# A change to a kernel

A Trainium2 kernel in raw Bass. Each change is traced through the code before it is run; then its result is given, and at the end why.

## The inputs

From the reference program:

~~~python
kernel_name = 'mk_conv_preact_d1_conv_nchw64_r2_933e22'
~~~

The reference program's inputs, by name, type and shape:

~~~text
x: float32 [4, 32, 128, 128]
L0_conv_qw: float32 [32, 32, 3, 3]
L0_conv_qb: float32 [32]
L0_conv_kw: float32 [32, 32, 3, 3]
L0_conv_kb: float32 [32]
L0_conv_vw: float32 [32, 32, 3, 3]
L0_conv_vb: float32 [32]
L0_conv_gq: float32 [128]
L0_conv_bq: float32 [128]
L0_conv_gk: float32 [128]
L0_conv_bk: float32 [128]
L0_conv_gv: float32 [128]
L0_conv_bv: float32 [128]
L0_conv_bias_table: float32 [225, 8]
L0_conv_proj_w: float32 [128, 128]
L0_conv_proj_b: float32 [128]
L0_conv_c1w: float32 [32, 32, 3, 3]
L0_conv_c1b: float32 [32]
L0_conv_c2w: float32 [32, 32, 3, 3]
L0_conv_c2b: float32 [32]
~~~

## The kernel

This version passes the check below. Parts that the changes do not touch are left out, as marked.

~~~python
from contextlib import ExitStack
import numpy as np
import concourse.bass as bass
from concourse import mybir
F32 = mybir.dt.float32
F16 = mybir.dt.float16
BF16 = mybir.dt.bfloat16
ALU = mybir.AluOpType
ACT = mybir.ActivationFunctionType
AX = mybir.AxisListType
RMAX = bass.bass_isa.ReduceOp.max
P = 128
B, C, IMG = 4, 32, 128
WIN = 16
TS = WIN // 2
TOK = TS * TS
E = 4 * C
HEADS = 8
HD = E // HEADS
HP = HEADS // 2
NROW = IMG // WIN
NWIN = IMG // WIN
PAIRS = NROW * NWIN // 2
G = IMG // 2
NT = G * G
HROWS = WIN + 2
HWIN = HROWS * TS
QKV = 3 * E
VW = 2 * HD + 1
GN_EPS = 1e-5
LN_EPS = 1e-5
SCALE = (C // HEADS) ** -0.5
XN_UP = 64.0
W_TOP = 16.0
QK_TOP = 8192.0
F16_TOP = 60000.0
LN_BOUND = float(E) ** 0.5
GN_BOUND = float(IMG)
GQ, BQ, GK, BK, GV, BV, PB, C1B, EVEN, ODD, C2B = range(11)
NVEC = 11
T1R = 5
T1N = (G + 1) // T1R
# ... lines 43 to 49 stand in the diff
        def psum(name, shape, dt=F32):
            return ctx.enter_context(nc.psum_tensor(name, shape, dt))
        def sem(name):
            return ctx.enter_context(nc.semaphore(name))
# ... lines 54 to 56 left out
        pt_ps = psum("pt_ps", [P, HP, P])
        o_ps = psum("o_ps", [P, HP, 2, VW])
        ox_ps = psum("ox_ps", [P, 512])
# ... lines 60 to 67 stand in the diff
        w_hi = sb("w_hi", [P, 4, QKV], F16)
        w_lo = sb("w_lo", [P, 4, QKV], F16)
        bst = sb("bst", [P, QKV])
        b_parts = sb("b_parts", [P, QKV], BF16)
        b_tmp = sb("b_tmp", [P, QKV], BF16)
        biasS = sb("biasS", [P, 2, HP * TOK])
        projw = sb("projw", [P, P])
        projg = sb("projg", [P, P])
        w1s = sb("w1s", [P, 4, P])
        w2s = sb("w2s", [P, 4, P])
        w1_hi = sb("w1_hi", [P, 4, P], F16)
        w1_lo = sb("w1_lo", [P, 4, P], F16)
        w2_hi = sb("w2_hi", [P, 4, P], F16)
        w2_lo = sb("w2_lo", [P, 4, P], F16)
        A_VEC, A_PROJ, A_C1, A_C2 = 3, 11, 12, 13
        amax = sb("amax", [P, 14])
        amax_all = sb("amax_all", [P, 14])
        vb = sb("vb", [P, 2])
        bound = sb("bound", [P, 2])
        up = sb("up", [P, 2])
        wtop = sb("wtop", [P, 2])
        w_up = sb("w_up", [P, 2])
# ... lines 90 to 93 left out
        cw = sb("cw", [P, 3])
        sw = sb("sw", [P, 3])
        eps_y = sb("eps_y", [P, 3])
        cqk = sb("cqk", [P, 4])
        qk_aff = sb("qk_aff", [P, 4])
        s_inv = sb("s_inv", [P, 1])
        neg_half = sb("neg_half", [P, 4])
        pbias = sb("pbias", [P, 1])
        wait_slot = sb("wait_slot", [P, 1])
        wait_exp = sb("wait_exp", [P, 1])
# ... lines 104 to 111 stand in the diff
        hst = [sb(f"hst{i}", [P, T1R, G + 1]) for i in range(6)]
# ... lines 113 to 116 left out
        xs = [sb(f"xs{i}", [P, NWIN, HWIN]) for i in range(2)]
        xnf = [sb(f"xnf{i}", [P, NWIN, HWIN]) for i in range(2)]
        x_hi = [sb(f"x_hi{i}", [P, 4, NWIN * TOK], F16) for i in range(2)]
        x_lo = [sb(f"x_lo{i}", [P, 4, NWIN * TOK], F16) for i in range(2)]
# ... lines 121 to 133 left out
        on = [sb(f"on{i}", [P, 2, 2, HP, HD]) for i in range(2)]
        qk_t = [sb(f"qk_t{i}", [P, 2, 2 * P]) for i in range(2)]
        q_hi = [sb(f"q_hi{i}", [P, 4, 2, TOK], F16) for i in range(2)]
        q_lo = [sb(f"q_lo{i}", [P, 4, 2, TOK], F16) for i in range(2)]
        k_hi = [sb(f"k_hi{i}", [P, 2 * P], F16) for i in range(2)]
        k_lo = [sb(f"k_lo{i}", [P, 2 * P], F16) for i in range(2)]
        loaded_qkv = sem("loaded_qkv")
        loaded_consts = sem("loaded_consts")
        zeroed = sem("zeroed")
        amax_done = sem("amax_done")
# ... lines 144 to 149 stand in the diff
        h_split = sem("h_split")
# ... lines 151 to 154 left out
        setup_pool = sem("setup_pool")
        setup_act = sem("setup_act")
        setup_pe = sem("setup_pe")
        weights_ready = sem("weights_ready")
        loaded_xst = sem("loaded_xst")
        loaded_xs = [sem(f"loaded_xs{i}") for i in range(2)]
        gn_chain = sem("gn_chain")
        gn_pe = sem("gn_pe")
        gn_dve = sem("gn_dve")
# ... lines 164 to 172 stand in the diff
        ln_var_eps = sem("ln_var_eps")
# ... lines 174 to 177 left out
        qkt_done = sem("qkt_done")
        qk_hi_done = sem("qk_hi_done")
        qk_split = sem("qk_split")
        scores_done = sem("scores_done")
# ... lines 182 to 189 left out
        normed = sem("normed")
# ... lines 191 to 199 left out
        res_added = sem("res_added")
# ... lines 201 to 203 left out
        scores_bank = sem("scores_bank")
# ... lines 205 to 213 stand in the diff
            for i in HEAD:
                if tile is not None and tile_first:
                    tile(b - 1, T2N - len(HEAD) + HEAD.index(i))
                step(i, b * PAIRS, b * (PAIRS // 2), b * NROW, b * (NROW // 2), 0)
# ... lines 218 to 236 stand in the diff
        c1_bank = [c_ps[t % 2 if t < 4 else (t + 2) % 4] for t in range(T1N)]
        c2_bank = [c_ps[k] for k in (3, 0, 1, 2, 3, 2, 3, 2)]
        split_in = {25: (0,), 26: (1,), 27: (2,), 28: (3,), 29: (4,), 30: (5,), 32: (6,)}
# ... lines 240 to 246 stand in the diff
            image(B - 1, False)
        def has(n):
            return 0 <= n < PAIRS
        block = ctx.enter_context(nc.Block())
        @block.sync
        def _(sp):
            def load(dst, src, done):
                sp.dma_start(dst[tuple(slice(None) for _ in dst.shape)], src).then_inc(done, 16)
            for dst, src in ((vec, vecs), (wst, wqkv), (bst, bqkv), (ones_f, sel_ones)):
                load(dst, src, loaded_qkv)
            def row(b, r):
                if r >= 2:
                    sp.wait_ge(xn_done, b * NROW + r)
                else:
                    sp.wait_ge(xn_done, b * NROW + 1)
                sp.dma_start(xs[r % 2][:, :, :], x_sh[b, :, r, :].rearrange("p (w t) -> p w t", w=NWIN)).then_inc(
                    loaded_xs[r % 2], 16)
# ... lines 264 to 266 left out
            def image(b, followed):
# ... lines 268 to 279 left out
                for t in range(T2N):
                    sp.wait_ge(y_ready, b * T2N + (t + 1) + 1)
                    sp.dma_start(out[b, :, 512 * t:512 * (t + 1)], xf[t % NXF][:, :]).then_inc(stored[t % NXF], 16)
# ... lines 283 to 290 stand in the diff
            images(sp, image)
            for i in range(NXF):
                sp.wait_ge(stored[i], 16 * B * T2N // NXF + 16)
        @block.vector
        def _(v):
            n = [0]
            def link(ins):
                n[0] += 1
                ins.then_inc(setup_dve, 1)
                v.wait_ge(setup_dve, n[0])
            v.memset(neg_half[:, :], -0.5).then_inc(xr_begun, 1)
# ... lines 302 to 308 stand in the diff
            v.wait_ge(loaded_qkv, 16 * 4)
            for t in range(3):
                v.tensor_reduce(amax[:, t:t + 1], wst[:, :, E * t:E * (t + 1)], AX.XY, ALU.max,
                                apply_absolute_value=True)
            v.tensor_reduce(amax[:, A_VEC:A_PROJ], vec[:, 0:C1B + 1].unsqueeze(2), AX.X, ALU.max,
                            apply_absolute_value=True).then_inc(amax_done, 1)
            v.tensor_copy(ones_b[:, :], ones_f[:, :])
            v.wait_ge(setup_pool, 1)
            link(v.tensor_scalar(sw[:, :], amax_all[:, 0:3], 1e-15, None, ALU.max))
            link(v.reciprocal(cw[:, :], sw[:, :]))
            v.tensor_scalar(sw[:, :], cw[:, :], W_TOP, None, ALU.mult).then_inc(w_scaled, 1)
            v.wait_ge(w_scaled, 1)
# ... lines 321 to 353 stand in the diff
                v.tensor_scalar(wtop[:, :], amax_all[:, A_C1:A_C2 + 1], 1e-15, None, ALU.max)
                link(v.scalar_tensor_tensor(vb[:, 0:1], a_vec(GV), LN_BOUND, a_vec(BV), ALU.mult, ALU.add))
                v.reciprocal(w_up[:, :], wtop[:, :])
                link(v.scalar_tensor_tensor(vb[:, 1:2], amax_all[:, A_PROJ:A_PROJ + 1], float(E), vb[:, 0:1],
                                            ALU.mult, ALU.mult))
                v.tensor_scalar(w_up[:, :], w_up[:, :], W_TOP, None, ALU.mult)
                link(v.scalar_tensor_tensor(bound[:, 0:1], vb[:, 1:2], GN_BOUND, a_vec(PB), ALU.add, ALU.add))
                link(v.tensor_scalar(bound[:, 1:2], bound[:, 0:1], wtop[:, 0:1], 9.0 * C, ALU.mult, ALU.mult))
                link(v.tensor_scalar(bound[:, 1:2], bound[:, 1:2], a_vec(C1B), 1e-10, ALU.add, ALU.max))
                link(v.reciprocal(up[:, :], bound[:, :]))
                link(v.tensor_scalar(up[:, :], up[:, :], F16_TOP, None, ALU.mult))
                v.tensor_scalar(x_down[:, :], bound[:, 0:1], 1.0 / F16_TOP, None, ALU.mult)
                link(v.tensor_tensor(y_up[:, :], up[:, :], w_up[:, :], ALU.mult))
# ... lines 367 to 375 stand in the diff
                ins = v.bn_stats(gst[:, j, :], xst[:, 512 * j:512 * (j + 1)])
# ... lines 377 to 411 stand in the diff
                v.tensor_scalar(h_hi[:, rows, :], hst[t % 6][:, :, :], up[:, 1:2], None, ALU.mult).then_inc(
                    h_hi_done, 1)
# ... lines 414 to 419 stand in the diff
                    if done == T1N:
                        rows, edge = slice(T1R * BORDER1, G + 1), h[0:64, G:G + 1, :]
# ... lines 422 to 425 left out
                v.wait_ge(h_rows, b * 2 + zeros)
                for h in (h_hi, h_lo):
                    for q in range(4):
                        out_of = 0 if q % 2 else G
# ... lines 430 to 454 stand in the diff
                    if m >= 2:
# ... lines 456 to 460 left out
                    v.tensor_copy(wait_slot[:, :], vec[:, 0:1])
# ... lines 462 to 467 stand in the diff
                    if i == 7:
                        v.wait_ge(xr_begun, b * 4 + 5)
                    rows = xr[:, bass.ds((row0 + r) * TS, TS), :].rearrange("p i (w j) -> p w i j", w=NWIN)
                    v.tensor_tensor(rows, rows, ox_ps[:, :].rearrange("p (w i j) -> p w i j", w=NWIN, i=TS),
                                    ALU.add).then_inc(xr_added, 1)
                if has(i):
                    v.wait_ge(scores_done, p0 + (i + 1))
# ... lines 475 to 483 left out
                if has(i - 2):
# ... lines 485 to 490 left out
                    for par in range(2):
                        q = slice(64 * par, 64 * par + 64)
                        ins = v.tensor_tensor(
                            on[m % 2][q, :, par, :, :],
                            o_ps[q, :, :, HD * par:HD * (par + 1)].rearrange("p h w d -> p w h d"),
                            rs[m % 2][q, :, :].rearrange("p h w -> p w h").unsqueeze(3).to_broadcast(
# ... lines 497 to 502 stand in the diff
                    low(b, t)
            def result(b, t):
                v.wait_ge(c2_done, b * T2N + (t + 1))
                v.scalar_tensor_tensor(yt[t % 2][:, :], c2_bank[t], c2_scale[:, 0:1],
                                       xr[:, T2R * t:T2R * (t + 1), :].rearrange("p i j -> p (i j)"),
                                       ALU.mult, ALU.add).then_inc(res_added, 1)
                v.wait_ge(res_added, b * T2N + (t + 1) + RES0)
                v.wait_ge(xf_biased, b * T2N + (t + 1))
                v.scalar_tensor_tensor(xf[t % NXF][:, :], yt[t % 2][:, :], x_down[:, 0:1], xf[t % NXF][:, :],
                                       ALU.mult, ALU.add).then_inc(y_ready, 1)
            def image(b, followed):
# ... lines 514 to 516 left out
                low(b, 9)
# ... lines 518 to 543 stand in the diff
            for t in v_bd:
# ... lines 545 to 550 stand in the diff
                    ins = pool.memset(t[:, 1:G + 1, k:k + 1], 0.0)
            ins.then_inc(zeroed, 1)
            pool.wait_ge(zeroed, 1)
# ... lines 554 to 556 left out
            ins.then_inc(zeroed, 1)
# ... lines 558 to 577 stand in the diff
                if r >= 2 or not first:
                    pool.wait_ge(conv_done, p0 + (4 * r - 4))
                pool.tensor_tensor(at_offset(x_lo[r % 2], a), rows_under(xnf[r % 2], a),
                                   at_offset(x_hi[r % 2], a), ALU.subtract).then_inc(xlo_done, 1)
            def split(b, r):
                pool.wait_ge(xr_hi_done, b * NROW + (r + 1))
                rows = slice(TS * r + 1, TS * (r + 1) + 1)
                pool.tensor_tensor(xr_lo[:, rows, 1:G + 1], xr[:, TS * r:TS * (r + 1), :], xr_hi[:, rows, 1:G + 1],
                                   ALU.subtract).then_inc(xr_split, 1)
            def step(i, p0, h0, r0, rr0, row0, b=None, followed=False):
                if has(i + 4):
# ... lines 589 to 600 left out
                    pool.tensor_tensor(ln_nr[j][:, :], ln_nm[j][:, :], ln_rs[j][:, :], ALU.mult).then_inc(
                        ln_scales, 1)
                if has(i):
                    pool.wait_ge(maxed, p0 + (i + 1))
# ... lines 605 to 613 stand in the diff
                steps(pool, b, step, followed)
                split(b, NROW - 1)
# ... lines 616 to 622 left out
        def _(act):
            act.wait_ge(w_scaled, 1)
            for t in range(3):
# ... lines 626 to 638 stand in the diff
                    act.wait_ge(conv_done, p0 + (4 * r - 4))
                act.activation(at_offset(x_hi[r % 2], a), rows_under(xnf[r % 2], a), ACT.Copy).then_inc(
                    xhi_done, 1)
            def gelu(b, t, src, **scaled):
                act.activation(hst[t % 6][:, :, :], src, ACT.Gelu, **scaled).then_inc(gelu_done, 1)
# ... lines 644 to 650 left out
            def split(b, r):
                act.wait_ge(xr_added, b * NROW + (r + 1))
# ... lines 653 to 658 stand in the diff
                if i % 2 == 0 and has(i + 2):
                    h = (i + 2) // 2
                    act.wait_ge(tr_done, p0 + (2 * h + 2))
                    if h >= 2:
                        act.wait_ge(qk_split, h0 + (h - 1))
# ... lines 664 to 717 left out
                if 0 <= i < 4:
# ... lines 719 to 721 left out
                    act.activation(xr[:, rows, :].rearrange("p i j -> p (i j)"), xst[:, NT // 4 * i:NT // 4 * (i + 1)],
                                   ACT.Identity, scale=gm[:, 7:8], bias=gm[:, 6:7]).then_inc(xr_begun, 1)
                for r in split_in.get(i, ()):
                    split(b, r)
            def bias(b, t):
                act.wait_ge(xf_loaded[t % NXF], (b * (T2N // NXF) + (t // NXF + 1)) * 16)
                act.activation(xf[t % NXF][:, :], xf[t % NXF][:, :], ACT.Identity, bias=vec[:, C2B:C2B + 1]).then_inc(
                    xf_biased, 1)
            def image(b, followed):
# ... lines 731 to 739 stand in the diff
                if followed:
                    head(b + 1, step, bias, tile_first=True)
# ... lines 742 to 764 stand in the diff
                elif t < RAW1:
                    pe.wait_ge(h_raw, b * RAW1 + (t - 1))
                elif t < 6:
                    pe.wait_ge(biased, b * PAIRS + PAIRS)
# ... lines 769 to 779 left out
            def step(i, p0, h0, r0, rr0, row0, b=None, followed=False):
                if has(i + 4):
# ... lines 782 to 788 stand in the diff
                    pe.matmul(y, ones_b[0:96, :], b_parts[0:96, :], start=True, stop=False)
                    for a in range(4):
                        cols = {0: slice(0, E // 2), 3: slice(E // 2, E)}.get(a, slice(0, E))
# ... lines 792 to 855 left out
                if has(i - 3):
                    m = i - 3
                    pe.wait_ge(normed, p0 + (m + 1))
                    if m % 4 == 0 and m >= 4:
# ... lines 860 to 867 stand in the diff
# ... lines 868 to 870 left out
# ... lines 871 to 877 stand in the diff
# ... lines 878 to 881 left out
            def image(b, followed):
# ... lines 883 to 887 left out
                if followed:
                    mean_of_phases(b + 1, 2, gm[:, 2:3])
# ... lines 890 to 903 stand in the diff
    return p // (2 * C), p // C % 2, p % C
def _group_weights(w, e_out, shift):
    py, px, ci = _phases(P)
# ... lines 907 to 928 left out
    arrays, outputs = _lay_out(inputs)
# ... lines 930 to 933 left out
    conv_attention(nc, out=out, **args)
# ... lines 935 to 937 left out
def _lay_out(inputs):
    g = {k.replace("L0_conv_", ""): np.asarray(v) for k, v in inputs.items()}
    x = g["x"]
    xp = x.reshape(B, C, G, 2, G, 2).transpose(0, 3, 5, 1, 2, 4)
# ... lines 942 to 951 stand in the diff
    f_nat = (hd * (HD // 4) + c4) * 4 + py * 2 + px
    py, hd, c4, px = np.unravel_index(e, (2, HEADS, HD // 4, 2))
# ... lines 954 to 959 left out
    wqkv = np.concatenate([_row_weights(g["qw"], e_qk), _row_weights(g["kw"], e_qk), _row_weights(g["vw"], e_v)],
                          axis=2)
    bqkv = np.concatenate([g["qb"][e_qk[2]], g["kb"][e_qk[2]], g["vb"][e_v[2]]])
    bqkv = np.ascontiguousarray(np.broadcast_to(bqkv, (P, QKV)))
    w1 = _group_weights(g["c1w"], e_ph, (1, 1, -1))
    w2 = _group_weights(g["c2w"], e_ph, (-1, -1, 1))
# ... lines 966 to 968 left out
    bias_t = np.stack([full[:, :, [2 * hp + par for hp in order]] for par in range(2)])
    bias_t = np.broadcast_to(bias_t.transpose(0, 1, 3, 2)[:, :, :, None, :], (2, TOK, HP, 2, TOK))
    bias_t = np.ascontiguousarray(bias_t).reshape(P, 2, HP * TOK)
    proj_t = np.ascontiguousarray(g["proj_w"][e_m][:, r_v].T)
    even = (e // HD % 2 == 0).astype(np.float32)
    vecs = np.stack([g["gq"][f_nat], g["bq"][f_nat], g["gk"][f_nat], g["bk"][f_nat], g["gv"][r_v], g["bv"][r_v],
                     g["proj_b"][e_m], g["c1b"][e_ph[2]], even, 1 - even, g["c2b"][e_ph[2]]], axis=1)
    ident = np.eye(P, dtype=np.float32)
# ... lines 977 to 983 stand in the diff
~~~

## The check

Each version is built for the chip and then run in the instruction-level simulator with its race detector on. The run must end, and the outputs must be finite and agree with the reference within bounds. A version can fail by a data race, a semaphore race, a deadlock, NaN or inf, wrong values, a read of memory that it has not written, or a refusal by the build. The simulator fills memory that was never written with NaN and refuses most reads of bytes that still belong to an earlier tile.

## Change 1, to the kernel above

~~~diff
--- before.py
+++ after.py
@@ -43,7 +43,7 @@
 T2R = 8
 T2N = G // T2R
 NXF = 4
-def conv_attention(nc, x_al, x_sh, mask, wqkv, bqkv, bias_t, proj_t, vecs, w1, w2, ident, sel_mean, sel_ones, tok_ident, out):
+def conv_attention(nc, x_al, x_sh, wqkv, bqkv, bias_t, proj_t, vecs, w1, w2, ident, sel_mean, sel_ones, out):
     with ExitStack() as ctx:
         def sb(name, shape, dt=F32):
             return ctx.enter_context(nc.sbuf_tensor(name, shape, dt))
@@ -60,8 +60,6 @@
         vec = sb("vec", [P, NVEC])
         idf = sb("idf", [P, P])
         selm = sb("selm", [P, P])
-        tokid = sb("tokid", [P, TOK])
-        maskt = sb("maskt", [P, HWIN])
         ones_f = sb("ones_f", [P, P])
         ones_b = sb("ones_b", [P, P], BF16)
         wst = sb("wst", [P, 4, QKV])
@@ -104,8 +102,8 @@
         xst = sb("xst", [P, NT])
         gst = sb("gst", [P, 8, 6])
         gmv = sb("gmv", [P, 2])
+        xn_aff = sb("xn_aff", [P, 2])
         gm = sb("gm", [P, 8])
-        maskr = sb("maskr", [P, HWIN])
         xr = sb("xr", [P, G, G])
         xr_hi = sb("xr_hi", [P, G + 2, G + 2], F16)
         xr_lo = sb("xr_lo", [P, G + 2, G + 2], F16)
@@ -144,6 +142,8 @@
         w_scaled = sem("w_scaled")
         w_hi_done = sem("w_hi_done")
         c_scales = sem("c_scales")
+        bias_scaled = sem("bias_scaled")
+        bias_split = sem("bias_split")
         c_scaled = sem("c_scaled")
         c_hi_done = sem("c_hi_done")
         h_hi_done = sem("h_hi_done")
@@ -164,9 +164,12 @@
         gn_pool = sem("gn_pool")
         image_scaled = sem("image_scaled")
         xr_begun = sem("xr_begun")
+        xn_scales = sem("xn_scales")
+        xn_raw = sem("xn_raw")
         xn_done = sem("xn_done")
         xhi_done = sem("xhi_done")
         xlo_done = sem("xlo_done")
+        xlo_last = sem("xlo_last")
         conv_done = sem("conv_done")
         ln_stats = sem("ln_stats")
         ln_moments = sem("ln_moments")
@@ -205,9 +208,9 @@
         y_ready = sem("y_ready")
         stored = [sem(f"stored{i}") for i in range(NXF)]
         RES0 = 1
-        BODY, BODIES = 8, 2
+        FIRST, BODY, BODIES = 4, 8, 2
         HEAD = range(-4, 0)
-        EPILOGUE = range(BODY * (1 + BODIES), PAIRS + 4)
+        EPILOGUE = range(FIRST + BODY * BODIES, PAIRS + 4)
         head_pair = [hp for bank in range(2) for hp in range(bank, HP, 2)]
         c_ps = [y_ps[0][:, :], y_ps[1][:, :], s_ps[:, 0, :], s_ps[:, 1, :]]
         def head(b, step, tile=None, tile_first=False):
@@ -218,19 +221,21 @@
                 if tile is not None and not tile_first:
                     tile(b - 1, T2N - len(HEAD) + HEAD.index(i))
         def steps(e, b, step, followed):
-            for i in range(BODY):
+            for i in range(FIRST):
                 step(i, b * PAIRS, b * (PAIRS // 2), b * NROW, b * (NROW // 2), 0, b, followed)
             with e.Fori(0, BODIES) as t:
-                for i in range(BODY, 2 * BODY):
+                for i in range(FIRST, FIRST + BODY):
                     step(i, b * PAIRS + t * BODY, b * (PAIRS // 2) + t * (BODY // 2), b * NROW + t * (BODY // 4),
                          b * (NROW // 2) + t * (BODY // 8), t * (BODY // 4), b, followed)
             for i in EPILOGUE:
                 step(i, b * PAIRS, b * (PAIRS // 2), b * NROW, b * (NROW // 2), 0, b, followed)
+        def inner(a):
+            return slice(1, TS) if a == 0 else slice(0, TS - 1) if a == 3 else slice(0, TS)
         def at_offset(t, a):
-            return t[:, a, :].rearrange("p (w i j) -> p w i j", w=NWIN, i=TS)
+            return t[:, a, :].rearrange("p (w i j) -> p w i j", w=NWIN, i=TS)[:, :, inner(a), :]
         def rows_under(t, a):
             g = t[:, :, :].rearrange("p w (i z j) -> p w i z j", z=2, j=TS)
-            return g[:, :, a // 2:a // 2 + TS, a % 2, :]
+            return g[:, :, a // 2 + inner(a).start:a // 2 + inner(a).stop, a % 2, :]
         def by_head(y):
             return y.rearrange("p (y h x) -> p h y x", y=2, h=HEADS)
         c1_in = {28: (0,), 29: (1,), 30: (2,), 31: (3,), 32: (4, 5), 33: (6, 7), 34: (8,), 35: (9, 10)}
@@ -240,7 +245,7 @@
         low_in = {32: (0, 1, 2, 3), 33: (4, 5), 34: (6, 7), 35: (8,)}
         RAW1 = 4
         BORDER1 = 10
-        parts_of = ((0,), (1,), (2, 3), ())
+        parts_of = ((0,), (1, 2), (3,), ())
         def images(e, image):
             with e.Fori(0, B - 1) as b:
                 image(b, True)
@@ -283,8 +288,8 @@
                     if 1 <= t < T2N - NXF + 1:
                         reload(b, t + NXF - 1)
             sp.dma_start(xst[:, :], x_al[0]).then_inc(loaded_xst, 16)
-            for dst, src in ((selm, sel_mean), (maskt, mask), (projw, proj_t), (w1s, w1), (w2s, w2), (idf, ident),
-                             (tokid, tok_ident), (biasS, bias_t)):
+            for dst, src in ((selm, sel_mean), (projw, proj_t), (w1s, w1), (w2s, w2), (idf, ident),
+                             (biasS, bias_t)):
                 load(dst, src, loaded_consts)
             for r in range(4):
                 row(0, r)
@@ -302,7 +307,7 @@
             v.memset(wait_slot[:, :], 0.0).then_inc(xn_done, 1)
             v.memset(s_inv[:, :], 0.0).then_inc(res_added, RES0)
             v.memset(pbias[:, :], 0.0).then_inc(y_ready, 1)
-            v.memset(maskr[:, :], 0.0).then_inc(stored[0], 16)
+            v.memset(up[:, :], 0.0).then_inc(stored[0], 16)
             v.memset(gm[:, :], 0.0).then_inc(stored[1], 16)
             v.memset(w_up[:, :], 0.0).then_inc(stored[2], 16)
             v.memset(y_up[:, :], 0.0).then_inc(stored[3], 16)
@@ -321,33 +326,31 @@
             link(v.tensor_scalar(cw[:, :], sw[:, :], XN_UP, None, ALU.mult))
             for t in range(3):
                 cols = slice(E * t, E * (t + 1))
-                v.tensor_scalar(bst[:, cols], bst[:, cols], cw[:, t:t + 1], None, ALU.mult)
+                v.tensor_scalar(bst[:, cols], bst[:, cols], cw[:, t:t + 1], None, ALU.mult).then_inc(bias_scaled, 1)
             link(v.tensor_tensor(eps_y[:, :], cw[:, :], cw[:, :], ALU.mult))
-            gb = amax_all[:, A_VEC:A_VEC + 4].rearrange("p (j k) -> p j k", k=2)
-            v.tensor_scalar(cqk[:, 0:2], gb[:, :, 0], LN_BOUND, 1e-15, ALU.mult, ALU.max)
-            link(v.tensor_scalar(eps_y[:, :], eps_y[:, :], LN_EPS, None, ALU.mult))
-            link(v.tensor_tensor(cqk[:, 2:4], cqk[:, 0:2], gb[:, :, 1], ALU.add))
-            link(v.reciprocal(cqk[:, 0:2], cqk[:, 2:4]))
-            v.tensor_tensor(s_inv[:, :], cqk[:, 2:3], cqk[:, 3:4], ALU.mult)
-            link(v.tensor_scalar(cqk[:, 0:2], cqk[:, 0:2], QK_TOP, None, ALU.mult))
-            v.tensor_scalar(s_inv[:, :], s_inv[:, :], SCALE / (QK_TOP * QK_TOP), None, ALU.mult)
-            for j in range(2):
-                v.tensor_scalar(qk_aff[:, 2 * j:2 * j + 2], vec[:, 2 * j:2 * j + 2], cqk[:, j:j + 1], None, ALU.mult)
-            for t in range(3):
-                cols = slice(E * t, E * (t + 1))
-                v.wait_ge(w_hi_done, t + 1)
-                v.scalar_tensor_tensor(w_lo[:, :, cols], wst[:, :, cols], sw[:, t:t + 1], w_hi[:, :, cols],
-                                       ALU.mult, ALU.subtract)
-            for j in range(3):
-                link(v.tensor_copy(b_tmp[:, :], bst[:, :]))
-                v.tensor_copy(b_parts[32 * j:32 * j + 32, :], b_tmp[32 * j:32 * j + 32, :])
-                link(v.tensor_tensor(bst[:, :], bst[:, :], b_tmp[:, :], ALU.subtract))
-            v.tensor_copy(wait_slot[:, :], vec[:, 0:1]).then_inc(weights_ready, 1)
-            v.wait_ge(loaded_consts, 16 * 8)
-            v.tensor_reduce(amax[:, A_PROJ:A_PROJ + 1], projw[:, :], AX.X, ALU.max, apply_absolute_value=True)
-            v.tensor_reduce(amax[:, A_C1:A_C1 + 1], w1s[:, :, :], AX.XY, ALU.max, apply_absolute_value=True)
-            v.tensor_reduce(amax[:, A_C2:A_C2 + 1], w2s[:, :, :], AX.XY, ALU.max, apply_absolute_value=True).then_inc(
-                amax_done, 1)
+            def low_weights():
+                for t in range(3):
+                    cols = slice(E * t, E * (t + 1))
+                    v.wait_ge(w_hi_done, t + 1)
+                    v.scalar_tensor_tensor(w_lo[:, :, cols], wst[:, :, cols], sw[:, t:t + 1], w_hi[:, :, cols],
+                                           ALU.mult, ALU.subtract).then_inc(weights_ready, 1)
+            def qk_scales():
+                gb = amax_all[:, A_VEC:A_VEC + 4].rearrange("p (j k) -> p j k", k=2)
+                v.tensor_scalar(cqk[:, 0:2], gb[:, :, 0], LN_BOUND, 1e-15, ALU.mult, ALU.max)
+                link(v.tensor_scalar(eps_y[:, :], eps_y[:, :], LN_EPS, None, ALU.mult))
+                link(v.tensor_tensor(cqk[:, 2:4], cqk[:, 0:2], gb[:, :, 1], ALU.add))
+                link(v.reciprocal(cqk[:, 0:2], cqk[:, 2:4]))
+                v.tensor_tensor(s_inv[:, :], cqk[:, 2:3], cqk[:, 3:4], ALU.mult)
+                link(v.tensor_scalar(cqk[:, 0:2], cqk[:, 0:2], QK_TOP, None, ALU.mult))
+                v.tensor_scalar(s_inv[:, :], s_inv[:, :], SCALE / (QK_TOP * QK_TOP), None, ALU.mult)
+                for j in range(2):
+                    v.tensor_scalar(qk_aff[:, 2 * j:2 * j + 2], vec[:, 2 * j:2 * j + 2], cqk[:, j:j + 1], None, ALU.mult)
+            def largest():
+                v.wait_ge(loaded_consts, 16 * 6)
+                v.tensor_reduce(amax[:, A_PROJ:A_PROJ + 1], projw[:, :], AX.X, ALU.max, apply_absolute_value=True)
+                v.tensor_reduce(amax[:, A_C1:A_C1 + 1], w1s[:, :, :], AX.XY, ALU.max, apply_absolute_value=True)
+                v.tensor_reduce(amax[:, A_C2:A_C2 + 1], w2s[:, :, :], AX.XY, ALU.max, apply_absolute_value=True).then_inc(
+                    amax_done, 1)
             def conv_scales():
                 v.wait_ge(setup_pool, 2)
                 a_vec = lambda k: amax_all[:, A_VEC + k:A_VEC + k + 1]
@@ -367,9 +370,14 @@
                 link(v.reciprocal(y_down[:, :], y_up[:, :]))
                 v.tensor_scalar(projg[:, :], projw[:, :], vec[:, GV:GV + 1], up[:, 0:1], ALU.mult, ALU.mult)
                 v.wait_ge(setup_pe, 1)
-                v.tensor_scalar(pbias[:, :], ox_ps[:, 0:1], vec[:, PB:PB + 1], up[:, 0:1], ALU.add, ALU.mult)
+                v.tensor_scalar(pbias[:, :], pt_ps[:, 0, 0:1], vec[:, PB:PB + 1], up[:, 0:1], ALU.add, ALU.mult)
                 v.tensor_tensor(c2_scale[:, :], y_down[:, 1:2], up[:, 0:1], ALU.mult).then_inc(c_scales, 1)
                 v.wait_ge(c_scales, 1)
+            def low_conv_weights():
+                for j, (w, hi, lo) in enumerate(((w1s, w1_hi, w1_lo), (w2s, w2_hi, w2_lo))):
+                    v.wait_ge(c_hi_done, j + 1)
+                    v.scalar_tensor_tensor(lo[:, :, :], w[:, :, :], w_up[:, j:j + 1], hi[:, :, :], ALU.mult,
+                                           ALU.subtract).then_inc(c_scaled, 1)
             def stats(b, j):
                 if j == 0:
                     v.wait_ge(loaded_xst, 16 * b + 16)
@@ -377,35 +385,38 @@
                 if j == 7:
                     ins.then_inc(gn_chain, 1)
             def moments(b):
-                v.wait_ge(gn_chain, b * 6 + 1)
+                v.wait_ge(gn_chain, b * 7 + 1)
                 v.tensor_copy(wait_slot[:, :], vec[:, 0:1])
                 v.bn_aggr(gmv[:, :], gst[:, :, :]).then_inc(gn_dve, 1)
-            def scales(b):
+            def scales(b, meanwhile=None):
                 v.wait_ge(gn_pe, b * 2 + 1)
                 v.tensor_copy(gm[:, 0:1], ox_ps[:, 0:1]).then_inc(gn_chain, 1)
-                v.wait_ge(gn_chain, b * 6 + 2)
+                v.wait_ge(gn_chain, b * 7 + 2)
                 v.tensor_tensor(gm[:, 1:2], gmv[:, 0:1], gm[:, 0:1], ALU.subtract).then_inc(gn_chain, 1)
-                v.wait_ge(gn_chain, b * 6 + 3)
+                v.wait_ge(gn_chain, b * 7 + 3)
                 v.scalar_tensor_tensor(gm[:, 2:3], gm[:, 1:2], gm[:, 1:2], gmv[:, 1:2], ALU.mult, ALU.add).then_inc(
                     gn_dve, 1)
                 v.wait_ge(gn_pe, b * 2 + 2)
                 v.tensor_scalar(gm[:, 3:4], ox_ps[:, 0:1], GN_EPS, None, ALU.add).then_inc(gn_dve, 1)
+                if meanwhile is not None:
+                    meanwhile()
                 v.wait_ge(gn_pool, b + 1)
-                v.tensor_scalar(maskr[:, :], maskt[:, :], gm[:, 4:5], XN_UP, ALU.mult, ALU.mult)
+                v.tensor_scalar(xn_aff[:, 0:1], gm[:, 4:5], XN_UP, None, ALU.mult).then_inc(gn_chain, 1)
+                v.wait_ge(gn_chain, b * 7 + 4)
+                v.scalar_tensor_tensor(xn_aff[:, 1:2], gm[:, 0:1], -1.0, xn_aff[:, 0:1], ALU.mult, ALU.mult).then_inc(
+                    xn_scales, 1)
+            def start_scales(b):
                 v.tensor_tensor(gm[:, 7:8], gm[:, 4:5], up[:, 0:1], ALU.mult).then_inc(gn_chain, 1)
-                v.wait_ge(gn_chain, b * 6 + 4)
+                v.wait_ge(gn_chain, b * 7 + 5)
                 v.tensor_tensor(gm[:, 5:6], gm[:, 0:1], gm[:, 7:8], ALU.mult).then_inc(gn_chain, 1)
-                v.wait_ge(gn_chain, b * 6 + 5)
+                v.wait_ge(gn_chain, b * 7 + 6)
                 v.tensor_tensor(gm[:, 6:7], pbias[:, :], gm[:, 5:6], ALU.subtract).then_inc(gn_chain, 1)
-                v.wait_ge(gn_chain, b * 6 + 6)
-            def row(r, r0, rr0, first=False):
-                v.wait_ge(loaded_xs[r % 2], (rr0 + (r // 2 + 1)) * 16)
-                if not first:
-                    v.wait_ge(xlo_done, (r0 + (r - 1)) * 4)
-                v.scalar_tensor_tensor(
-                    xnf[r % 2][:, :, :], xs[r % 2][:, :, :], gm[:, 0:1],
-                    maskr[:, :].unsqueeze(1).to_broadcast([P, NWIN, HWIN]),
-                    ALU.subtract, ALU.mult).then_inc(xn_done, 1)
+                v.wait_ge(gn_chain, b * 7 + 7)
+            def row(r, r0):
+                v.wait_ge(xn_raw, r0 + (r + 1))
+                t = xnf[r % 2][:, :, :].rearrange("p w (i j) -> p w i j", j=TS)
+                v.memset(t[0:C, :, 1:HROWS - 1, 0:1], 0.0)
+                v.memset(t[3 * C:4 * C, :, 1:HROWS - 1, TS - 1:TS], 0.0).then_inc(xn_done, 1)
             def low(b, t):
                 rows = slice(T1R * t, T1R * (t + 1))
                 v.wait_ge(gelu_done, b * T1N + (t + 1))
@@ -414,6 +425,12 @@
                 v.wait_ge(h_hi_done, b * T1N + (t + 1))
                 v.scalar_tensor_tensor(h_lo[:, rows, :], hst[t % 6][:, :, :], up[:, 1:2], h_hi[:, rows, :],
                                        ALU.mult, ALU.subtract).then_inc(h_split, 1)
+            def last_part(r, p0, r0, first=False):
+                v.wait_ge(xhi_done, (r0 + r) * 4 + 4)
+                if not first:
+                    v.wait_ge(conv_done, p0 + (4 * r - 4))
+                v.tensor_tensor(at_offset(x_lo[r % 2], 3), rows_under(xnf[r % 2], 3), at_offset(x_hi[r % 2], 3),
+                                ALU.subtract).then_inc(xlo_last, 1)
             def border(b, done, zeros):
                 v.wait_ge(h_split, b * T1N + done)
                 for h in (h_hi, h_lo):
@@ -430,25 +447,6 @@
                         ins = v.memset(h[32 * q:32 * q + 32, rows, out_of:out_of + 1], 0.0)
                 ins.then_inc(h_border, 1)
             def step(i, p0, h0, r0, rr0, row0, b=None, followed=False):
-                if i % 4 == 0 and 2 <= (i + 8) // 4 < NROW:
-                    row((i + 8) // 4, r0, rr0)
-                if i % 2 == 1 and has(i + 1):
-                    h = (i + 1) // 2
-                    v.wait_ge(qkt_done, h0 + (h + 1))
-                    if h >= 2:
-                        v.wait_ge(scores_done, p0 + (2 * h - 2))
-                    for par in range(2):
-                        v.tensor_scalar(q_hi[h % 2][:, :, par, :],
-                                        qk_t[h % 2][:, 0, :].rearrange("p (w t) -> p w t", w=4), vec[:, EVEN + par:EVEN + par + 1], None, ALU.mult)
-                    v.tensor_copy(k_hi[h % 2][:, :], qk_t[h % 2][:, 1, :]).then_inc(qk_hi_done, 1)
-                    v.wait_ge(qk_hi_done, h0 + (h + 1))
-                    for par in range(2):
-                        v.scalar_tensor_tensor(q_lo[h % 2][:, :, par, :],
-                                               qk_t[h % 2][:, 0, :].rearrange("p (w t) -> p w t", w=4),
-                                               vec[:, EVEN + par:EVEN + par + 1], q_hi[h % 2][:, :, par, :],
-                                               ALU.mult, ALU.subtract)
-                    v.tensor_tensor(k_lo[h % 2][:, :], qk_t[h % 2][:, 1, :], k_hi[h % 2][:, :],
-                                    ALU.subtract).then_inc(qk_split, 1)
                 if has(i + 4):
                     m = i + 4
                     v.wait_ge(conv_done, p0 + (m + 1))
@@ -462,6 +460,18 @@
                     for t in range(3):
                         ins = v.bn_aggr(ln_mv[m % 2][:, t, :], ln_st[m % 2][:, t, :])
                     ins.then_inc(ln_moments, 1)
+                if i % 2 == 1 and has(i + 1):
+                    h = (i + 1) // 2
+                    v.wait_ge(qk_hi_done, h0 + (h + 1))
+                    for par in range(2):
+                        v.scalar_tensor_tensor(q_lo[h % 2][:, :, par, :],
+                                               qk_t[h % 2][:, 0, :].rearrange("p (w t) -> p w t", w=4),
+                                               vec[:, EVEN + par:EVEN + par + 1], q_hi[h % 2][:, :, par, :],
+                                               ALU.mult, ALU.subtract)
+                    v.tensor_tensor(k_lo[h % 2][:, :], qk_t[h % 2][:, 1, :], k_hi[h % 2][:, :],
+                                    ALU.subtract).then_inc(qk_split, 1)
+                if i % 4 == 3 and 2 <= (i + 9) // 4 < NROW:
+                    row((i + 9) // 4, r0)
                 if i % 4 == 3 and i >= 7:
                     r = (i - 7) // 4
                     v.wait_ge(proj_done, r0 + (r + 1))
@@ -497,6 +507,18 @@
                                 [64, 2, HP, HD]),
                             ALU.mult)
                     ins.then_inc(normed, 1)
+                if i % 2 == 0 and has(i + 2):
+                    h = (i + 2) // 2
+                    v.wait_ge(qkt_done, h0 + (h + 1))
+                    if h >= 2:
+                        v.wait_ge(scores_done, p0 + (2 * h - 2))
+                    for par in range(2):
+                        v.tensor_scalar(q_hi[h % 2][:, :, par, :],
+                                        qk_t[h % 2][:, 0, :].rearrange("p (w t) -> p w t", w=4),
+                                        vec[:, EVEN + par:EVEN + par + 1], None, ALU.mult)
+                    v.tensor_copy(k_hi[h % 2][:, :], qk_t[h % 2][:, 1, :]).then_inc(qk_hi_done, 1)
+                if i % 4 == 2 and 2 <= (i + 8) // 4 < NROW:
+                    last_part((i + 8) // 4, p0, r0)
                 if i >= PAIRS - 4 and followed:
                     stats(b + 1, i - (PAIRS - 4))
                 for t in low_in.get(i, ()):
@@ -518,26 +540,35 @@
                 border(b, BORDER1, 1)
                 if followed:
                     scales(b + 1)
-                    row(0, (b + 1) * NROW, (b + 1) * (NROW // 2), first=False)
-                    row(1, (b + 1) * NROW, (b + 1) * (NROW // 2), first=False)
+                    start_scales(b + 1)
+                    row(0, (b + 1) * NROW)
+                    row(1, (b + 1) * NROW)
                 for t in range(BORDER1, T1N):
                     low(b, t)
                 border(b, T1N, 2)
                 for t in range(T2N - len(HEAD)):
+                    if followed and t % 2 == 0:
+                        last_part(t // 2, (b + 1) * PAIRS, (b + 1) * NROW)
                     result(b, t)
                 if followed:
                     head(b + 1, step, result)
                 else:
                     for t in range(T2N - len(HEAD), T2N):
                         result(b, t)
-            conv_scales()
             for j in range(8):
                 stats(0, j)
             moments(0)
-            scales(0)
-            row(0, 0, 0, first=True)
-            row(1, 0, 0, first=True)
+            low_weights()
+            scales(0, meanwhile=largest)
+            qk_scales()
+            row(0, 0)
+            conv_scales()
+            start_scales(0)
+            last_part(0, 0, 0, first=True)
+            row(1, 0)
+            last_part(1, 0, 0, first=True)
             head(0, step)
+            low_conv_weights()
             images(v, image)
         @block.gpsimd
         def _(pool):
@@ -545,6 +576,10 @@
                 pool.memset(t[:, :, :, :], 0.0)
             for t in on:
                 pool.memset(t[:, :, :, :, :], 0.0)
+            for t in x_hi + x_lo:
+                g = t[:, :, :].rearrange("p a (w i j) -> p a w i j", w=NWIN, i=TS)
+                pool.memset(g[:, 0, :, 0:1, :], 0.0)
+                pool.memset(g[:, 3, :, TS - 1:TS, :], 0.0)
             for t in (xr_hi, xr_lo):
                 for k in (0, G + 1):
                     pool.memset(t[:, k:k + 1, :], 0.0)
@@ -558,20 +593,25 @@
             pool.wait_ge(zeroed, 2)
             pool.wait_ge(amax_done, 1)
             pool.partition_all_reduce(amax_all[:, 0:A_PROJ], amax[:, 0:A_PROJ], P, RMAX).then_inc(setup_pool, 1)
-            pool.wait_ge(amax_done, 2)
-            pool.partition_all_reduce(amax_all[:, A_PROJ:A_C2 + 1], amax[:, A_PROJ:A_C2 + 1], P, RMAX).then_inc(
-                setup_pool, 1)
-            pool.wait_ge(c_scales, 1)
-            for j, w in enumerate((w1s, w2s)):
-                pool.tensor_scalar(w[:, :, :], w[:, :, :], w_up[:, j:j + 1], None, ALU.mult).then_inc(c_scaled, 1)
-            for j, (w, hi, lo) in enumerate(((w1s, w1_hi, w1_lo), (w2s, w2_hi, w2_lo))):
-                pool.wait_ge(c_hi_done, j + 1)
-                pool.tensor_tensor(lo[:, :, :], w[:, :, :], hi[:, :, :], ALU.subtract).then_inc(c_scaled, 1)
+            pool.wait_ge(bias_scaled, 3)
+            n = [0]
+            def bias_link(ins):
+                n[0] += 1
+                ins.then_inc(bias_split, 1)
+                pool.wait_ge(bias_split, n[0])
+            for j in range(3):
+                bias_link(pool.tensor_copy(b_tmp[:, :], bst[:, :]))
+                bias_link(pool.tensor_copy(b_parts[32 * j:32 * j + 32, :], b_tmp[32 * j:32 * j + 32, :]))
+                bias_link(pool.tensor_tensor(bst[:, :], bst[:, :], b_tmp[:, :], ALU.subtract))
             def begin(b, first):
                 pool.wait_ge(gn_dve, b * 3 + 3)
                 pool.tensor_tensor(gm[:, 4:5], gm[:, 3:4], neg_half[:, 0:1], ALU.pow).then_inc(gn_pool, 1)
+                if first:
+                    pool.wait_ge(amax_done, 2)
+                    pool.partition_all_reduce(amax_all[:, A_PROJ:A_C2 + 1], amax[:, A_PROJ:A_C2 + 1], P, RMAX).then_inc(
+                        setup_pool, 1)
                 for r in range(2):
-                    for a in range(4):
+                    for a in range(3):
                         part(r, a, b * PAIRS, b * NROW, first)
             def part(r, a, p0, r0, first=False):
                 pool.wait_ge(xhi_done, (r0 + r) * 4 + a + 1)
@@ -605,9 +645,8 @@
                     pool.tensor_tensor(sc[i % 4][:, :, :, :], sc[i % 4][:, :, :, :],
                                        mx[i % 2][:, :, :].unsqueeze(3).to_broadcast([P, HP, 2, TOK]),
                                        ALU.subtract).then_inc(shifted, 1)
-                if 2 <= (i + 8) // 4 < NROW:
-                    for a in parts_of[i % 4]:
-                        part((i + 8) // 4, a, p0, r0)
+                if i % 4 < 3 and 2 <= (i + 8) // 4 < NROW:
+                    part((i + 8) // 4, i % 4, p0, r0)
                 for r in split_in.get(i, ()):
                     split(b, r)
             def image(b, followed):
@@ -626,13 +665,14 @@
                 cols = slice(E * t, E * (t + 1))
                 act.activation(w_hi[:, :, cols], wst[:, :, cols], ACT.Identity, scale=sw[:, t:t + 1]).then_inc(
                     w_hi_done, 1)
-            for j, (w, hi) in enumerate(((w1s, w1_hi), (w2s, w2_hi))):
-                act.wait_ge(c_scaled, j + 1)
-                act.activation(hi[:, :, :], w[:, :, :], ACT.Copy).then_inc(c_hi_done, 1)
             act.wait_ge(zeroed, 2)
-            def begin(b, first, r):
-                for a in range(4):
-                    part(r, a, b * PAIRS, b * NROW, first)
+            def row(r, r0, rr0, first=False):
+                act.wait_ge(loaded_xs[r % 2], (rr0 + (r // 2 + 1)) * 16)
+                if not first:
+                    act.wait_ge(xlo_done, (r0 + (r - 1)) * 3)
+                    act.wait_ge(xlo_last, r0 + (r - 1))
+                act.activation(xnf[r % 2][:, :, :], xs[r % 2][:, :, :], ACT.Identity, scale=xn_aff[:, 0:1],
+                               bias=xn_aff[:, 1:2]).then_inc(xn_raw, 1)
             def part(r, a, p0, r0, first=False):
                 act.wait_ge(xn_done, r0 + (r + 1) + 1)
                 if r >= 2 or not first:
@@ -653,6 +693,8 @@
                 act.activation(xr_hi[:, TS * r + 1:TS * (r + 1) + 1, 1:G + 1], xr[:, TS * r:TS * (r + 1), :],
                                ACT.Copy).then_inc(xr_hi_done, 1)
             def step(i, p0, h0, r0, rr0, row0, b=None, followed=False):
+                if i % 4 == 3 and 2 <= (i + 9) // 4 < NROW:
+                    row((i + 9) // 4, r0, rr0)
                 if 2 <= (i + 8) // 4 < NROW:
                     for a in parts_of[i % 4]:
                         part((i + 8) // 4, a, p0, r0)
@@ -731,9 +773,14 @@
                 steps(act, b, step, followed)
                 for t in range(11, T1N):
                     c1_out(b, t)
+                if followed:
+                    act.wait_ge(xn_scales, b + 2)
+                    for r in range(2):
+                        row(r, (b + 1) * NROW, (b + 1) * (NROW // 2))
                 for r in range(2):
                     if followed:
-                        begin(b + 1, False, r)
+                        for a in range(4):
+                            part(r, a, (b + 1) * PAIRS, (b + 1) * NROW)
                     for t in (2 * r, 2 * r + 1):
                         bias(b, t)
                 act.activation(wait_exp[:, :], vec[:, 0:1], ACT.Exp)
@@ -742,23 +789,29 @@
                 else:
                     for t in range(T2N - len(HEAD), T2N):
                         bias(b, t)
-            begin(0, True, 0)
-            begin(0, True, 1)
+            act.wait_ge(xn_scales, 1)
+            for r in range(2):
+                row(r, 0, 0, first=True)
+            for r in range(2):
+                for a in range(4):
+                    part(r, a, 0, 0, first=True)
             act.activation(wait_exp[:, :], vec[:, 0:1], ACT.Exp)
+            act.wait_ge(c_scales, 1)
+            for j, (w, hi) in enumerate(((w1s, w1_hi), (w2s, w2_hi))):
+                act.activation(hi[:, :, :], w[:, :, :], ACT.Identity, scale=w_up[:, j:j + 1]).then_inc(c_hi_done, 1)
+            act.wait_ge(gn_chain, 7)
             head(0, step)
             images(act, image)
         @block.tensor
         def _(pe):
-            pe.wait_ge(loaded_consts, 16 * 8)
-            pe.matmul(ox_ps[:, 0:1], projw[:, :], vec[:, BV:BV + 1], start=True, stop=True).then_inc(setup_pe, 1)
-            pe.wait_ge(weights_ready, 1)
-            pe.wait_ge(zeroed, 2)
+            pe.wait_ge(loaded_consts, 16 * 6)
+            pe.matmul(pt_ps[:, 0, 0:1], projw[:, :], vec[:, BV:BV + 1], start=True, stop=True).then_inc(setup_pe, 1)
             def mean_of_phases(b, n, of):
                 pe.wait_ge(gn_dve, b * 3 + n)
                 pe.matmul(ox_ps[:, 0:1], selm[:, :], of, start=True, stop=True).then_inc(gn_pe, 1)
             def c1(b, t):
                 if t == 0:
-                    pe.wait_ge(c_scaled, 4)
+                    pe.wait_ge(c_scaled, 2)
                 pe.wait_ge(xr_split, b * NROW + min((T1R * (t + 1) - 1) // TS, NROW - 1) + 1)
                 if t < 2:
                     pe.wait_ge(ln_v, b * PAIRS + PAIRS - 1 + t)
@@ -782,7 +835,8 @@
                     m = i + 4
                     r, s = m // 4, m % 4
                     if s == 0:
-                        pe.wait_ge(xlo_done, (r0 + (r + 1)) * 4)
+                        pe.wait_ge(xlo_done, (r0 + (r + 1)) * 3)
+                        pe.wait_ge(xlo_last, r0 + (r + 1))
                     if m >= 2:
                         pe.wait_ge(ln_v, p0 + (m - 1))
                     y = y_ps[m % 2][:, 0:QKV]
@@ -860,8 +914,10 @@
                         pe.wait_ge(xr_added, r0 + m // 4)
                     for w in range(2):
                         c0 = P * (m % 4) + TOK * w
-                        ins = pe.matmul(ox_ps[:, c0:c0 + TOK], on[m % 2][:, w, :, :, :].rearrange(
-                            "p a h d -> p (a h d)"), tokid[:, :], start=True, stop=True)
+                        pe.transpose(ox_ps[:, c0:c0 + TOK], on[m % 2][TOK:P, w, :, :, :].rearrange(
+                            "p a h d -> p (a h d)"), idf[TOK:P, TOK:P])
+                        ins = pe.transpose(ox_ps[0:P // 2, c0:c0 + TOK], on[m % 2][0:TOK, w, 0, :, :].rearrange(
+                            "p h d -> p (h d)"), idf[0:TOK, 0:TOK])
                     ins.then_inc(ot_done, 1)
             def c2(b, t):
                 if t == 0:
@@ -871,7 +927,7 @@
                 if 1 <= t < 4:
                     pe.wait_ge(gelu_done, b * T1N + (10 + t))
                 elif t >= 4:
-                    pe.wait_ge(res_added, b * T2N + (1, 4, 5, 6)[t - 4] + RES0)
+                    pe.wait_ge(res_added, b * T2N + (3, 4, 5, 6)[t - 4] + RES0)
                 for a in range(4):
                     ay, ax = a // 2, a % 2
                     for n, (ww, hh) in enumerate(((w2_hi, h_hi), (w2_hi, h_lo), (w2_lo, h_hi))):
@@ -890,14 +946,18 @@
                 for t in range(T2N - len(HEAD)):
                     c2(b, t)
                 if followed:
-                    pe.wait_ge(res_added, b * T2N + 3 + RES0)
+                    pe.wait_ge(res_added, b * T2N + 2 + RES0)
                     head(b + 1, step, c2)
                 else:
                     for t in range(T2N - len(HEAD), T2N):
                         c2(b, t)
             mean_of_phases(0, 1, gmv[:, 0:1])
             mean_of_phases(0, 2, gm[:, 2:3])
+            pe.wait_ge(weights_ready, 3)
+            pe.wait_ge(bias_split, 9)
+            pe.wait_ge(zeroed, 2)
             head(0, step)
+            pe.wait_ge(c_scales, 1)
             images(pe, image)
 def _phases(n):
     p = np.arange(P)
@@ -942,10 +1002,7 @@
     x_al = np.ascontiguousarray(xp).reshape(B, P, NT)
     win = np.zeros((B, C, NROW, NWIN, HROWS, HROWS), x.dtype)
     win[..., 1:-1, 1:-1] = x.reshape(B, C, NROW, WIN, NWIN, WIN).transpose(0, 1, 2, 4, 3, 5)
-    inside = np.zeros((HROWS, HROWS), np.float32)
-    inside[1:-1, 1:-1] = 1.0
     x_sh = np.stack([win[..., c:c + 2 * TS:2] for c in range(4)], axis=1).reshape(B, P, NROW, NWIN * HWIN)
-    mask = np.repeat(np.stack([inside[:, c:c + 2 * TS:2] for c in range(4)]), C, axis=0).reshape(P, HWIN)
     e = np.arange(E)
     order = [hp for bank in range(2) for hp in range(bank, HP, 2)]
     hd, py, c4, px = np.unravel_index(e, (HEADS, 2, HD // 4, 2))
@@ -977,7 +1034,6 @@
     sel_mean = (e[:, None] % C == e[None, :] % C).astype(np.float32) / 4
     sel_ones = np.zeros((P, P), np.float32)
     sel_ones[[0, 32, 64]] = 1.0
-    tok_ident = np.tile(np.eye(TOK, dtype=np.float32), (2, 1))
-    arrays = dict(x_al=x_al, x_sh=x_sh, mask=mask, wqkv=wqkv, bqkv=bqkv, bias_t=bias_t, proj_t=proj_t, vecs=vecs,
-                  w1=w1, w2=w2, ident=ident, sel_mean=sel_mean, sel_ones=sel_ones, tok_ident=tok_ident)
+    arrays = dict(x_al=x_al, x_sh=x_sh, wqkv=wqkv, bqkv=bqkv, bias_t=bias_t, proj_t=proj_t, vecs=vecs,
+                  w1=w1, w2=w2, ident=ident, sel_mean=sel_mean, sel_ones=sel_ones)
     return {k: np.ascontiguousarray(v) for k, v in arrays.items()}, None
~~~

### Trace

1. Hunks in order.
- The arguments `mask`, `tok_ident` and the tensors `tokid`, `maskt`, `maskr` go; `xn_aff` [P, 2] arrives.
- New semaphores: `bias_scaled`, `bias_split`, `xn_scales`, `xn_raw`, `xlo_last`.
- Loop: `FIRST, BODY, BODIES = 4, 8, 2`; the `Fori` body is i = 4..11, the epilogue starts at 20.
- `inner(a)` trims one row for a = 0 and a = 3; `parts_of` changes.
- `loaded_consts` counts six loads.
- Vector setup splits into functions; `pbias` reads `pt_ps`; `gn_chain` counts 7 per image; Vector `row` is two memsets; `last_part` is new; the q/k split moves.
- Pool zeroes edge rows of `x_hi`, `x_lo`, takes the bias split, and does three parts per row.
- Scalar takes `row` and the scaling of the conv `hi` weights.
- PE: setup matmul into `pt_ps`; new waits; two transposes into `ox_ps` replace the `tokid` matmul; two `res_added` counts change.

2. The two transposes. Before, one matmul with `on[m % 2][:, w, :, :, :]` (K = 128) wrote `ox_ps[:, c0:c0 + TOK]`. Now the first transpose reads `on[m % 2][TOK:P, w, :, :, :]` with `idf[TOK:P, TOK:P]`: operands on partitions 64..127, so the row tile starts at 64. Its free size is 2·4·16 = 128, so it writes partitions 0..127, columns c0..c0+63. The second reads `on[m % 2][0:TOK, w, 0, :, :]` with `idf[0:TOK, 0:TOK]`: operands on partitions 0..63, row tile at 0, free size 64, output `ox_ps[0:P // 2, c0:c0 + TOK]`. Shapes and dtypes (fp32 in, fp32 out) fit.

3. Values of those transposes. Vector writes `on[q, :, par, ...]` with q = 64·par onward, and the rest stays at Pool's zero. The first transpose gives zeros on partitions 0..63 and the par = 1 data on 64..127; the second overwrites 0..63 with the par = 0 data. If the two land in that order the result equals the old sum.

4. Is that order, and the bank, protected? `ox_ps` is [P, 512] fp32, exactly one 2 KiB bank. For m = 0 (i = 3): w = 0 gives c0 = 0, and both transposes write partitions 0..63, columns 0..63, so quadrants 0 and 1 of one bank. Then w = 1 gives c0 = 64, and its first transpose (row tile 64) follows the row-tile-0 transpose directly. No `wait_ge` stands between any of the four, and only the last carries `then_inc(ot_done, 1)`. The Trainium skill, page "PSUM — Partial Sum Buffer", states that matmuls start and finish in program order, but also that different row tiles may not access one bank at the same time, that software must synchronise them, and that two such writes of one tiling mode into one bank and quadrant raise the collision or give wrong sums. Program order therefore does not close it: writes from different row tiles overlap in time. This is a PSUM bank conflict on every pair m of every image, first at b = 0, i = 3.

5. Setup order, in search of an earlier stop. Vector runs `stats`, `moments`, `low_weights` (waits `w_hi_done`, which Scalar gives after `w_scaled`), then `scales`. PE needs `loaded_consts` at 96 (six loads) and `gn_dve` 1, 2. Vector raises `gn_dve` to 3, then `largest` raises `amax_done` to 2. Pool passes `bias_scaled` 3, the nine links, `gn_dve` 3, gives `gn_pool` 1, then `setup_pool` 2. Scalar waits `xn_scales` 1, and rows 0 and 1 give `xn_raw` 2. Vector `row(0)` takes `xn_done` to 2, `conv_scales` gives `c_scales`, `last_part(0)` needs `xhi_done` 4, which Scalar reaches with `xn_done` 2. `row(1)` gives 3, and `last_part(1)` needs 8. No cycle forms.

6. `pt_ps` for the setup matmul. Vector reads `pt_ps[:, 0, 0:1]` after `setup_pe` and before `c_scales`; PE waits `c_scales` 1 before `images`. The lines where PE next writes `pt_ps` are left out. The old clash with `ox_ps` is gone.

7. `gn_chain`. Per image: stats 1, scales 2, 3, 4, `start_scales` 5, 6, 7; the waits `b * 7 + 1` to `+ 7` match. Scalar's `act.wait_ge(gn_chain, 7)` covers `gm[:, 6:8]` for image 0. For later images the `xn_done` wait in Scalar's `part` covers it, since Vector's `row(0)` follows `start_scales(b + 1)`. `start_scales(0)` follows `conv_scales`, whose `v.wait_ge(c_scales, 1)` orders `up` and `pbias`.

8. Loop bounds. Trip t = 0 runs i = 4..11, t = 1 stands for 12..19, the epilogue covers 20..35. At i = 7 and 11, `row((i + 9) // 4)` gives r = 4, 5, and with the trip offset 6, 7. Parts at i = 4..11 serve r = 3, 4, then 5, 6; i = 20..23 serve r = 7. Row 2 comes at i = -1 in the head, row 3 at i = 3. The line `if i == 7: v.wait_ge(xr_begun, b * 4 + 5)` now runs twice with one value, which is harmless. The `xr_added` block at i = 7, 11 serves r = 0, 1, then 2, 3; the epilogue resumes at i = 23 with r = 4. `m >= 4` for m = i - 3 matters only at m % 4 = 0: i = 7, 11, both true. `h >= 2` holds from i = 2. Other conditions on i are in lines left out.

9. Reuse of `xnf` and `x_lo`. Scalar `row(r)` waits `xlo_done` (r0 + r - 1)·3 and `xlo_last` r0 + r - 1, so the readers of row r - 2 in the same slot are done; for r = 2 these are 3 and 1. `last_part(2)` at i = 2 needs `xhi_done` 12; Scalar does parts 0, then 1 and 2, then 3 at i = 0, 1, 2. It also needs `conv_done` 4, from the head. PE at m = 8 (i = 4) needs `xlo_done` 9 and `xlo_last` 3, both given by i = 2. The counts close.

10. Masked edges. Part a reads window rows a + 2i; a = 0, i = 0 is row 0 and a = 3, i = 7 is row 17. `inner` skips both, and Pool's memsets zero them before `zeroed`. Column 0 is phase 0, j = 0 (partitions 0..31); column 17 is 3 + 2·7 (partitions 96..127). The Vector memsets match. The first memset has no increment of its own, but `xn_done` follows it on the in-order Vector queue.

11. c2 banks. Banks by t are 3, 0, 1, 2, 3, 2, 3, 2. Tile 4 reuses bank 3 (result 0); its wait rises to 3. The next head writes `y_ps[0]`, `y_ps[1]`, read by results 1 and 2. PE now waits for 2 results before the head, which covers bank 0; with `tile_first` false, step -4 writes `y_ps[0]`, then c2(4) waits for 3 results, then step -3 writes `y_ps[1]`. That order closes the reuse.

12. Conv weights and bias. Scalar writes `hi` after `c_scales`; Vector writes `lo` after `c_hi_done` and gives `c_scaled` 2, the new PE wait. Each Pool bias instruction is linked, and PE waits `bias_split` 9 and `weights_ready` 3.

13. Weighing. The counts, loop shift and edge zeroing close on the printed lines. The one open fault is step 4: back-to-back PE writes from row tiles 64 and 0 into quadrants 0 and 1 of the `ox_ps` bank, with no wait between them. It is present on every schedule and is reached at i = 3 of image 0. The forecast is a data race in the form of a PSUM bank conflict.

Verdict before the run: it fails with a data race (chance of passing: 33 in 100).

### Result

The version failed with a data race.

~~~text
PsumBankConflict: PSUM bank conflict (core 0): PE WRITE(ox_ps) and the earlier PE WRITE(ox_ps) both use PSUM bank 7, partitions 0-31, and nothing orders them: the earlier instruction is PE instruction #238 and engine PE is only synchronized with PE instructions through #217. PSUM collision: two Tensor Engine matmuls from different row tiles (stationary operands at SBUF partitions 64 and 0, tiling mode 64x128) write the same PSUM bank quadrant (partitions 0-127 and 0-63) without ordering. The PE array runs different row tiles of one tiling mode concurrently; on trn2 this is NRT error 1004 (PSUM_COLLISION) at 4 or more fp32 columns per matmul and silently wrong sums at 1-2 columns.
Prior Instruction I-5011 :  PE Matmult wait:S[normed]>=R[PE_tmp_4836] out=[dt.float32@ox_ps_set:[[512, 128], [1, 64]]] in=[dt.float32@idf_set+8256:[[128, 64], [1, 64]], dt.float32@on0_set+16384:[[256, 64], [1, 128]]] start_tensor_calc=True stop_tensor_calc=True is_transpose=True tile_size=(64, 128) tile_position=(64, 0) 
Current Instruction I-5012 :  PE Matmult out=[dt.float32@ox_ps_set:[[512, 64], [1, 64]]] in=[dt.float32@idf_set:[[128, 64], [1, 64]], dt.float32@on0_set:[[256, 64], [1, 64]]] start_tensor_calc=True stop_tensor_calc=True is_transpose=True tile_size=(64, 64) tile_position=(0, 0) 
~~~

## Trying a fix

Step 4 found this fault: I-5011 (row tile 64, `ox_ps` partitions 0-127) and I-5012 (row tile 0, partitions 0-63) meet unordered in bank 7. The repair tried forms both halves from one row tile, still without `tokid`; full-height operands also cover the w = 0 to w = 1 handover.

~~~diff
--- before.py
+++ after.py
@@ -915,8 +915,8 @@
                     for w in range(2):
                         c0 = P * (m % 4) + TOK * w
-                        pe.transpose(ox_ps[:, c0:c0 + TOK], on[m % 2][TOK:P, w, :, :, :].rearrange(
-                            "p a h d -> p (a h d)"), idf[TOK:P, TOK:P])
-                        ins = pe.transpose(ox_ps[0:P // 2, c0:c0 + TOK], on[m % 2][0:TOK, w, 0, :, :].rearrange(
-                            "p h d -> p (h d)"), idf[0:TOK, 0:TOK])
+                        pe.matmul(ox_ps[:, c0:c0 + TOK], on[m % 2][:, w, :, :, :].rearrange(
+                            "p a h d -> p (a h d)"), idf[:, 0:TOK], start=True, stop=False)
+                        ins = pe.matmul(ox_ps[:, c0:c0 + TOK], on[m % 2][:, w, :, :, :].rearrange(
+                            "p a h d -> p (a h d)"), idf[:, TOK:P], start=False, stop=True)
                     ins.then_inc(ot_done, 1)
             def c2(b, t):
~~~

Both matmuls take all 128 partitions of `on`, so every write here uses one row tile and queue order suffices. Columns 0..63 of `idf` select the par = 0 rows, columns 64..127 the par = 1 rows; their sum is the old `tokid` product. Each group closes before the next starts, and `ot_done` still counts once per pair. No tensor or semaphore is added. The remaining risk is a later race or deadlock in the reordered setup or the image handover. Chance of passing: 77 in 100.

The patched version passed the check.

The run confirms that the one hunk, tested alone, clears the conflict and that the reordered setup and the image handover pass; the patched version was not run on a chip. The patch cures the fault: all four products of a pair now use one full row tile. It keeps `tokid` out but gives up the transposes of half the partitions for accumulating matmuls over all 128. The printed lines show no second place to mend.

## Why change 1 failed

The Trainium skill, page "PSUM — Partial Sum Buffer", gives the rule: different row tiles may not access one bank at the same time, and software must keep them apart. Before the change, the `tokid` matmul contracted over all 128 partitions, so these writes shared one row tile and queue order was enough.

A chip would be harmed: each write has 64 fp32 columns, above the 4 at which the page reports error 1004.

The trace in hindsight. Step 4 decided it: it set the two row tiles against the single bank of `ox_ps` and found no wait between the transposes. One phrase of step 6 is false: the earlier version had no clash on `ox_ps`, since `conv_scales()` read it before `moments(0)` raised `gn_dve`, which PE's next write of `ox_ps` waited on.

Steps 6 and 8 rested partly on left-out lines: the next PE write of `pt_ps` and the other conditions on i. The patched version keeps those lines, the loop shift, the edge zeroing and the `res_added` counts, and it passed, so these doubts are settled for the simulator only. The values claimed in step 3 for an ordered pair of transposes are not run.

To carry over. When matmuls or transposes run on different row tiles, as when one full-height matmul is split into pieces whose operands start at different SBUF partitions, check whether their outputs share a PSUM bank and quadrant. If they do and both are in one tiling mode, PE program order does not protect them; they need a semaphore wait or an explicit drain between them, separate banks or quadrants, or operands that put them back on one row tile.
